# A change to a kernel

A Trainium2 kernel in raw Bass. Each change is traced through the code before it is run; then its result is given, and at the end why.

## The inputs

From the reference program:

~~~python
kernel_name = 'mk_seq_preln_d1_jaxref_r8_ab4b14'
~~~

The reference program's inputs, by name, type and shape:

~~~text
L0_attn_x: float32 [4, 1024, 128]
L0_attn_Wq: float32 [128, 128]
L0_attn_Wk: float32 [128, 128]
L0_attn_Wv: float32 [128, 128]
L0_attn_Wo: float32 [128, 128]
L0_attn_W_down_kv: float32 [128, 32]
L0_attn_W_up_k: float32 [32, 128]
L0_attn_W_up_v: float32 [32, 128]
L0_ffn_kernel: bfloat16 [128, 128]
L0_ffn_input_scale: float32 [1]
L0_ffn_kernel_scale: float32 [1]
L0_ffn_bias: bfloat16 [128]
~~~

## The kernel

This version passes the check below. Parts that the changes do not touch are left out, as marked.

~~~python
import concourse.bass as bass
from concourse import mybir
from contextlib import ExitStack
F32 = mybir.dt.float32
BF16 = mybir.dt.bfloat16
I32 = mybir.dt.int32
ALU = mybir.AluOpType
ACT = mybir.ActivationFunctionType
AX = mybir.AxisListType
B, S, D = 4, 1024, 128
H, HD = 16, 8
DL = 32
P = 128
NT = B * S // P
NB = S // P
HG = 4
G = H // HG
CH = 512
VW = HD + 1
SCALE = 1.0 / (float(D) ** 0.5 + 1e-8)
CLAMP = 10000.0
EPS = 1e-5
SCORE_BOUND = 40.0
VALUE_BOUND = 1e16
NORM_LIMIT = (SCORE_BOUND / SCALE) ** 2 / 1.02
PLUS, MINUS = range(2)
NEG, POS = range(2)
NAN_SCALE = 3.0e38 / (464.0 * 464.0)
TABLE = 2 * S - P
PARTS = 3
PRODUCTS = 8
STAGED = 4
STORED = 3
KL = S // 2
KP = S - 2 * P
KN = 2 * KP
def key_cols(v, kc):
    at = KP + (kc - 2) * P if v == 1 else KL + kc * P if kc < 2 else (kc - 2) * P
    return slice(at, at + P)
PIECES = ("early keys", "early queries", "late keys", "late queries")
FIRST_PIECES = ("early queries -", "early keys -", "early queries +", "early keys", "late keys", "late queries")
def pieces_made(b, piece):
    if b == 0:
        return FIRST_PIECES.index(piece) + 1
    return len(FIRST_PIECES) + len(PIECES) * (b - 1) + PIECES.index(piece) + 1
def pieces_out(b, which):
    return 2 * b + (1 if b > 0 else 0)
RSQRT_MAGIC = float(0x5F3759DF)
UNITS = 2 * B
QUADS = UNITS * G * NB
SLOTS = 2 * QUADS
UNIT_QUADS = G * NB
STREAM = 2 * UNIT_QUADS
RING = 4
F32_GROUPS = 1
FIRST_ORDER = (0, 1, 2, 3, 4, 5, 6, 7)
SECOND_ORDER = (4, 5, 6, 7, 2, 3, 0, 1)
ORDERS = [tuple(4 * ((_qh + _i) % 2) + _i // 2 for _i in range(NB)) for _qh in range(2)]
WORK, PV = 7, 6
def place_of(quad):
    unit, rest = divmod(quad, UNIT_QUADS)
    g, i = divmod(rest, NB)
    return unit, g, (ORDERS[unit % 2] if quad >= 2 * NB else SECOND_ORDER if quad >= NB else FIRST_ORDER)[i]
def variant(quad):
    unit, _, kc = place_of(quad)
    r = kc - 4 * (unit % 2)
    if r < 0 or r > 3:
        return (PLUS if r < 0 else MINUS), None
    if r < 2:
        return PLUS, (0, (r + 1) * P, (1 - r) * P)
    return MINUS, (r * P, CH, 2 * P)
FIXED = [0]
for _s in range(SLOTS):
    FIXED.append(FIXED[-1] + (variant(_s // 2)[1] is not None))
FIRST_VALUES = 1
JOBS = [(FIRST_VALUES, "v", 0), (3, "v", 1), (10, "q", 1), (22, "n", 0)]
def is_shared(unit):
    return unit // 2 < B - 1
TAIL_ROWS = [28 if not is_shared(_u) else 34 if _u % 2 else 30 for _u in range(UNITS)]
TAIL_PRODUCTS = [30 if not is_shared(_u) else 36 if _u % 2 else 34 for _u in range(UNITS)]
# ... lines 81 to 92 left out
LOOPED_UNITS = 2 * B
JOB_ORDER = [(_k, _i) for _, _k, _i in JOBS] + [(_k, UNITS + _n) for _n in range(LOOPED_UNITS) for _k in ("proj", "xqT", "y")]
PE_SIDE = {_q: (_k, _i) for _q, _k, _i in JOBS}
DVE_SIDE = {_q + (_q > FIRST_VALUES): (_k, _i) for _q, _k, _i in JOBS}
def build(nc, x, wq, wkT, wvT, wo, wd, wuk, wuv, w8, s_in, s_k, bias, decay_rows, decay_table,
          const_cols, out, qt_dram, kt_dram, qp_dram, kp_dram):
    with ExitStack() as ctx:
        def sb(name, shape, dt=F32):
            return ctx.enter_context(nc.sbuf_tensor(name, shape, dt))
        def sem(name):
            return ctx.enter_context(nc.semaphore(name))
        X = sb("X", [P, 2, NB, D])
# ... lines 105 to 115 left out
        V = sb("V", [P, NT, H, VW])
        probs = sb("probs", [P, RING, HG, CH])
        decay = sb("decay", [P, 2, S])
        pv_out = sb("pv_out", [P, 2, CH])
        o_raw = sb("o_raw", [P, 2, CH])
# ... lines 121 to 123 left out
        OT = sb("OT", [P, 2, CH])
# ... lines 125 to 155 left out
        mv = sb("mv", [P, NB, 2])
        rs = sb("rs", [P, 3, NB])
        stats2 = sb("stats2", [P, 4, 6])
        mv2 = sb("mv2", [P, 4, 2])
        rs2 = sb("rs2", [P, 3, 4])
        tops = sb("tops", [P, 2, B])
        tops_T = sb("tops_T", [B, 2 * P])
        oks = sb("oks", [P, 8])
        ones = sb("ones", [P, 1])
        factors = sb("factors", [1, 2 * S])
        one_row = sb("one_row", [1, P])
        eps = sb("eps", [P, 1])
        unread = sb("unread", [P, 3])
        flag = sb("flag", [1, 1], I32)
        gen = probs[:, :, :, :].rearrange("p r j n -> p (r j n)")
        g_clip, g_dec_s, g_p, g_pT_s = [gen[:, i * S:(i + 1) * S] for i in range(4)]
        g_otok = gen[:, 4 * S:5 * S]
        gen_k = Qs[:, :, :, :, :, :].rearrange("p g t h v n -> p (g t h v n)").bitcast(F32)
        g_table_s = gen_k[:, 0:TABLE]
        g_q, g_k = gen_k[0:HD, 2 * S:3 * S], gen_k[0:HD, 3 * S:4 * S]
        ps = ctx.enter_context(nc.psum_tensor("ps", [P, 8, CH], F32))
# ... lines 177 to 179 left out
        x_in = [sem(f"x_in{b}") for b in range(B)]
        x_quarter = [sem(f"x_quarter{i}") for i in range(2)]
        w_in = sem("w_in")
        eye_in = sem("eye_in")
        fold_in = sem("fold_in")
        wq_in = sem("wq_in")
        factors_in = sem("factors_in")
        factors_ps = sem("factors_ps")
        decay_ready = sem("decay_ready")
        const_in = sem("const_in")
        late_in = sem("late_in")
        dve_step = sem("dve_step")
        pool_step = sem("pool_step")
        tiles_clear = sem("tiles_clear")
        fold_pe = sem("fold_pe")
        fold_act = sem("fold_act")
        v_ones = sem("v_ones")
        stats_ready = sem("stats_ready")
        var_ready = sem("var_ready")
# ... lines 199 to 224 left out
        qk_done = sem("qk_done")
# ... lines 226 to 255 left out
        def halves(name, whole):
            return (sem(name), 1), (whole, UNITS)
# ... lines 258 to 264 left out
        LAST = UNITS - 1
        HALF = CH // 2
# ... lines 267 to 280 left out
        g_norm = sem("g_norm")
        g_otr = sem("g_otr")
        def emptied(kind, i):
            if kind in ("T", "q", "k", "v"):
                return {"T": xnT_ready, "q": q_sb, "k": k_sb, "v": v_sb}[kind], i + 1
            if kind in ("sp", "proj", "xqT", "y"):
                return {"sp": ot_ready, "proj": x1_ready, "xqT": xqT_ready, "y": y_ready}[kind], i + 1
            return {"turn": turned, "n": tops_ready, "flags": oks_ready, "flag": flag_ready}[kind], i + 1
        first_rows, second_rows = slice(0, 4), slice(4, NB)
        FACTOR_BANKS = (1, 2, 3, 5)
        block = ctx.enter_context(nc.Block())
        def rows(unit):
            return slice(unit * CH, (unit + 1) * CH)
        @block.sync
        def _(sp):
            x_t = x.rearrange("(t p) d -> p t d", p=P)
            def load_x(b):
                sp.dma_start(X[:, b % 2, :, :], x_t[:, b * NB:(b + 1) * NB, :]).then_inc(x_in[b], 16)
            sp.dma_start(X[:, 0, 0:2, :], x_t[:, 0:2, :]).then_inc(x_quarter[0], 16)
            sp.dma_start(X[:, 0, 4:NB, :], x_t[:, 4:NB, :]).then_inc(x_in[0], 16)
            sp.dma_start(factors[:, :], decay_rows[:, :]).then_inc(factors_in, 16)
            sp.dma_start(eye[:, :], const_cols[:, 0:P]).then_inc(eye_in, 16)
            sp.dma_start(wq_s[:, :], wq[:, :]).then_inc(wq_in, 16)
            sp.wait_ge(fold_in, 48)
            sp.dma_start(consts[:, :], const_cols[:, P:6 * P + 32 + HD + G]).then_inc(const_in, 16)
            sp.wait_ge(const_in, 16)
            load_x(1)
            sp.dma_start(bias_s[:, :], bias.broadcast_to([P, D])).then_inc(late_in, 16)
            sp.dma_start(scales[:, 0:1], s_in.broadcast_to([P, 1])).then_inc(late_in, 16)
            sp.dma_start(scales[:, 1:2], s_k.broadcast_to([P, 1])).then_inc(late_in, 16)
            def store_keys(b, piece, to, at):
                n = to.stop - to.start
                sp.wait_ge(parts_ready, pieces_made(b, piece))
                for j in range(STORED):
                    rows = slice(PARTS * j, min(PARTS * j + PARTS, PRODUCTS))
                    sp.dma_start(kp_dram[b, :, rows, to], parts[:, 0, j:j + 1, at:at + n]
                                 .broadcast_to([P, rows.stop - rows.start, n])).then_inc(parts_out[0], 16)
            def store_queries(b, piece, qh, signs=slice(0, 2)):
                sp.wait_ge(parts_ready, pieces_made(b, piece))
                cols = slice(signs.start * CH, signs.stop * CH)
                for j in range(STORED):
                    rows = slice(PARTS * j, min(PARTS * j + PARTS, PRODUCTS))
                    sp.dma_start(qp_dram[b, :, rows, qh * S + cols.start:qh * S + cols.stop],
                                 parts[:, 1, 0:rows.stop - rows.start, cols]).then_inc(parts_out[1], 16)
            def load_keys(b, g, cols, count):
                for i in range(2):
                    heads = slice(32 * i + HD * g, 32 * i + HD * g + HD)
                    k_rows = kp_dram[b].rearrange("(t p) r n -> p r t n", t=2)[heads, :, :, :]
                    sp.dma_start(Ks[64 * i:64 * i + 64, g, :, cols],
                                 k_rows.rearrange("d r t n -> (d r) t n")[:, :, cols]).then_inc(count, 16)
            def load_queries(b, g, halves, count):
                cols = slice(halves.start * S, halves.stop * S)
                for i in range(2):
                    heads = slice(32 * i + HD * g, 32 * i + HD * g + HD)
                    q_rows = qp_dram[b].rearrange("(t p) r n -> p r t n", t=2)[heads, :, :, :]
                    sp.dma_start(Qs[64 * i:64 * i + 64, g, :, halves, :, :].rearrange("p t h v n -> p t (h v n)"),
                                 q_rows.rearrange("d r t n -> (d r) t n")[:, :, cols]).then_inc(count, 16)
            def load_first_queries(g, v, count):
                for i in range(2):
                    heads = slice(32 * i + HD * g, 32 * i + HD * g + HD)
                    q_rows = qp_dram[0].rearrange("(t p) r n -> p r t n", t=2)[heads, :, :, :]
                    sp.dma_start(Qs[64 * i:64 * i + 64, g, :, 0, v, :],
                                 q_rows.rearrange("d r t n -> (d r) t n")[:, :, v * CH:(v + 1) * CH]).then_inc(count, 16)
            def stage(b, g):
                for which in range(2):
                    sp.wait_ge(parts_out[which], 16 * STORED * pieces_out(b + 1, which))
                load_keys(b, g, slice(0, KN), stage_in[g])
                load_queries(b, g, slice(0, 2), stage_in[g])
            def store_qk(b):
                cols = slice(b * S, (b + 1) * S)
                sp.wait_ge(k_sb, 2 * b + 2)
                sp.dma_start(kt_dram[:, cols], kT[:, :]).then_inc(kt_out, 16)
                sp.wait_ge(q_sb, 2 * b + 2)
                sp.dma_start(qt_dram[:, cols], qT[:, :]).then_inc(qt_out, 16)
            def load_x1(unit):
                if unit >= 2:
                    sp.wait_ge(stored[unit % 2], 16 * (unit // 2))
                sp.dma_start(X1[:, unit % 2, :].rearrange("p (t d) -> p t d", d=D),
                             x[rows(unit % UNITS), :].rearrange("(t p) d -> p t d", p=P)).then_inc(x1_in[unit % 2], 16)
            def store_result(unit):
                sp.wait_ge(res_ready, unit + 1)
                sp.dma_start(out[rows(unit % UNITS), :].rearrange("(t p) d -> p t d", p=P),
                             X1[:, unit % 2, :].rearrange("p (t d) -> p t d", d=D)).then_inc(stored[unit % 2], 16)
            def gather(group):
                unit, g = divmod(group, G)
                sp.wait_ge(pv_copied, group + 1)
                for j in range(HG):
                    h = HG * j + g
                    sp.dma_start(den[HD * h:HD * h + HD, unit % 2, :],
                                 pv_out[32 * j + HD:32 * j + HD + 1, group % 2, :].rearrange("p (c t) -> p c t", c=HD)
                                 ).then_inc(moved[group % 2], 16)
                    sp.dma_start(o_raw[HD * h:HD * h + HD, unit % 2, :],
                                 pv_out[32 * j:32 * j + HD, group % 2, :]).then_inc(moved[group % 2], 16)
# ... lines 374 to 387 left out
            def late_pieces(g):
                if g == 0:
                    store_keys(0, "late keys", slice(0, KL), 0)
                    store_qk(0)
                elif g == 1:
                    store_queries(0, "late queries", 1)
                    for first in range(F32_GROUPS):
                        stage(0, first)
                    for later in range(F32_GROUPS, G):
                        load_keys(0, later, slice(0, KL), stage_late[later])
                        load_queries(0, later, slice(1, 2), stage_late[later])
# ... lines 399 to 454 left out
        def _(pool):
            steps = [0]
            def chain(ins):
                steps[0] += 1
                ins.then_inc(pool_step, 1)
                pool.wait_ge(pool_step, steps[0])
            nc.gpsimd.memset(V[:, :, :, HD:VW], 1.0).then_inc(v_ones, 1)
            def inverse_std(moments, r):
                var, y, y2 = [r[:, k, :] for k in range(3)]
                chain(nc.gpsimd.tensor_scalar(var, moments[:, :, 1], EPS, None, ALU.add))
                chain(nc.gpsimd.tensor_scalar(y.bitcast(I32), var.bitcast(I32), -0.5, RSQRT_MAGIC, ALU.mult, ALU.add))
                for _ in range(3):
                    chain(nc.gpsimd.tensor_tensor(y2, y, y, ALU.mult))
                    chain(nc.gpsimd.tensor_tensor(y2, y2, var, ALU.mult))
                    chain(nc.gpsimd.tensor_scalar(y2, y2, -0.5, 1.5, ALU.mult, ALU.add))
                    chain(nc.gpsimd.tensor_tensor(y, y, y2, ALU.mult))
            def normalise(b):
                pool.wait_ge(stats_ready, b + 1)
                inverse_std(mv, rs)
                for half in range(2):
                    tiles = slice(4 * half, 4 * half + 4)
                    x4 = X[:, b % 2, tiles, :]
                    mean = mv[:, tiles, 0:1].broadcast_to([P, 4, D])
                    istd = rs[:, 1, tiles].rearrange("p (t o) -> p t o", o=1).broadcast_to([P, 4, D])
                    chain(nc.gpsimd.tensor_tensor(x4, x4, mean, ALU.subtract))
                    nc.gpsimd.tensor_tensor(x4, x4, istd, ALU.mult).then_inc(xn_ready[half], 1)
            def decayed_keys(v, cols, at):
                n = cols.stop - cols.start
                chain(nc.gpsimd.tensor_tensor(rest[:, at:at + n], kT[:, cols], decay[:, 1 - v, cols], ALU.mult))
            def decayed_queries(qh):
                cols = slice(qh * CH, (qh + 1) * CH)
                q2 = qT[:, cols].rearrange("p (o n) -> p o n", o=1).broadcast_to([P, 2, CH])
                chain(nc.gpsimd.tensor_tensor(rest.rearrange("p (v n) -> p v n", v=2), q2, decay[:, :, cols], ALU.mult))
            def split(which, n, at):
                r = rest[:, 0:n]
                to = [parts[:, which, k, at:at + n] for k in range(PARTS)]
                chain(nc.gpsimd.tensor_copy(to[0], r))
                chain(nc.gpsimd.tensor_tensor(r, r, to[0], ALU.subtract))
                chain(nc.gpsimd.tensor_copy(to[1], r))
                chain(nc.gpsimd.tensor_tensor(to[2], r, to[1], ALU.subtract))
                pool.sem_inc(parts_ready, 1)
            def split_queries_of_first_group(v):
                r, q = sq[:, 1, v * CH:(v + 1) * CH], Q0[:, v, :]
                to = [parts[:, 1, k, v * CH:(v + 1) * CH] for k in range(PARTS)]
                chain(nc.gpsimd.tensor_copy(to[0], q))
                chain(nc.gpsimd.tensor_tensor(r, q, to[0], ALU.subtract))
                chain(nc.gpsimd.tensor_copy(to[1], r))
                chain(nc.gpsimd.tensor_tensor(to[2], r, to[1], ALU.subtract))
                pool.sem_inc(parts_ready, 1)
            def stored_before(b, which, more):
                pool.wait_ge(parts_out[which], 16 * STORED * (pieces_out(b, which) + more))
            def early_parts(b):
                pool.wait_ge(k_sb, 2 * b + 2)
                pool.wait_ge(n_ps, b)
                stored_before(b, 0, 0)
                decayed_keys(PLUS, slice(0, 2 * P), 0)
                decayed_keys(MINUS, slice(2 * P, S), 2 * P)
                split(0, S, 0)
                pool.wait_ge(q_sb, 2 * b + 1)
                stored_before(b, 1, 0)
                decayed_queries(0)
                split(1, S, 0)
            def late_keys(b):
                stored_before(b, 0, 1)
                decayed_keys(PLUS, slice(2 * P, KP), 0)
                split(0, KL, 0)
            def late_queries(b):
                pool.wait_ge(q_sb, 2 * b + 2)
                stored_before(b, 1, 2 if b == 0 else 1)
                decayed_queries(1)
                split(1, S, 0)
            def squares(b):
                nc.gpsimd.tensor_tensor(sq[:, 0, :], qT[:, :], qT[:, :], ALU.mult)
                nc.gpsimd.tensor_tensor(sq[:, 1, :], kT[:, :], kT[:, :], ALU.mult).then_inc(sq_ready, 1)
            def to_grid(unit):
                pool.wait_ge(magic_ready, unit + 1)
                chain(nc.gpsimd.tensor_tensor(xs[:, :], xs[:, :], magic[:, :], ALU.add))
                nc.gpsimd.tensor_tensor(xs[:, :], xs[:, :], magic[:, :], ALU.subtract).then_inc(rounded, 1)
            def rows_istd(unit):
                pool.wait_ge(moments_ready, unit + 1)
                inverse_std(mv2, rs2)
                pool.sem_inc(istd_ready, 1)
            def result(unit):
                own = X1[:, unit % 2, :]
                y3 = yb[:, :].rearrange("p (t d) -> p t d", d=D)
                pool.wait_ge(y_ready, unit + 1)
                chain(nc.gpsimd.tensor_tensor(y3, y3, bias_s[:, :].rearrange("p (o d) -> p o d", o=1)
                                              .broadcast_to([P, 4, D]), ALU.add))
                nc.gpsimd.tensor_tensor(own, own, yb[:, :], ALU.add).then_inc(res_ready, 1)
            pool.wait_ge(q0_ready, 2)
            split_queries_of_first_group(MINUS)
            pool.wait_ge(decay_ready, 4)
            pool.wait_ge(k_sb, 2)
            decayed_keys(MINUS, slice(CH, S), 0)
            split(0, CH, 0)
            split_queries_of_first_group(PLUS)
            decayed_keys(PLUS, slice(0, 2 * P), 0)
            decayed_keys(MINUS, slice(2 * P, CH), 2 * P)
            split(0, CH, CH)
            late_keys(0)
            normalise(1)
            late_queries(0)
            squares(0)
            for b in range(B):
                if 0 < b < B - 1:
                    normalise(b + 1)
                if b > 0:
                    result(2 * b - 2)
                    rows_istd(2 * b - 1)
# ... lines 564 to 575 left out
            result(UNITS - 2)
            pool.wait_ge(flag_ready, 1)
            general = pool.value_load(flag[0:1, 0:1], min_val=0, max_val=1)
            with pool.If(general > 0):
                for unit in range(UNITS, 2 * UNITS):
                    rows_istd(unit)
                    to_grid(unit)
                    result(unit)
            with pool.Else():
                pool.nop()
        @block.scalar
        def _(act):
            act.dma_start(X[:, 0, 2:4, :], x.rearrange("(t p) d -> p t d", p=P)[:, 2:4, :]).then_inc(x_quarter[1], 16)
            act.dma_start(wkT_s[:, :], wkT[:, :]).then_inc(w_in, 16)
            act.dma_start(wvT_s[:, :], wvT[:, :]).then_inc(w_in, 16)
            for dst, src in ((wd_s, wd), (wuk_s, wuk), (wuv_s, wuv)):
                act.dma_start(dst[:, :], src[:, :]).then_inc(fold_in, 16)
            def deviation(n, moments, r):
                act.wait_ge(var_ready, n + 1)
                nc.scalar.activation(r[:, 0, :], moments[:, :, 1], ACT.Sqrt, bias=eps[:, :]).then_inc(std_ready, 1)
            act.wait_ge(tiles_clear, 1)
            nc.scalar.activation(unread[:, 0:1], ones[:, :], ACT.Sqrt)
            def spread_factors(half):
                for v in range(2):
                    act.wait_ge(factors_ps, 2 * half + v + 1)
                    nc.scalar.copy(decay[:, v, half * CH:(half + 1) * CH], ps[:, FACTOR_BANKS[2 * half + v], :]
                                   ).then_inc(decay_ready, 1)
            deviation(0, mv[:, first_rows, :], rs[:, :, first_rows])
            spread_factors(0)
            act.wait_ge(fold_pe, 1)
            nc.scalar.copy(wdown_T[:, :], ps[0:DL, 7, 0:D]).then_inc(fold_act, 1)
            act.wait_ge(fold_pe, 2)
            nc.scalar.copy(wk_eff[:, :], ps[:, 6, 0:D]).then_inc(fold_act, 1)
            nc.scalar.copy(wv_eff[:, :], ps[:, 6, D:2 * D]).then_inc(fold_act, 1)
            deviation(1, mv[:, second_rows, :], rs[:, :, second_rows])
            act.wait_ge(tr_ps, 1)
            nc.scalar.copy(xnT[:, 0:CH], ps[:, 4, :]).then_inc(xnT_ready, 1)
            spread_factors(1)
            nc.scalar.activation(unread[:, 1:2], ones[:, :], ACT.Exp, scale=SCALE)
            act.dma_start(wo_s[:, :], wo[:, :]).then_inc(late_in, 16)
            act.dma_start(w8_s[:, :], w8[:, :]).then_inc(late_in, 16)
            act.wait_ge(km0_ready, 2)
            nc.scalar.copy(kT[:, 0:CH], ps[:, 5, :]).then_inc(k_sb, 1)
            act.wait_ge(tr_ps, 2)
            nc.scalar.copy(xnT[:, CH:S], ps[:, 7, :]).then_inc(xnT_ready, 1)
            act.wait_ge(q0_ready, 2)
            nc.scalar.copy(qT[:, 0:CH], ps[:, 6, :]).then_inc(q_sb, 1)
            def second_keys():
                act.wait_ge(km0_ready, 3)
                nc.scalar.copy(kT[:, CH:S], ps[:, 6, :]).then_inc(k_sb, 1)
            for s in range(SLOTS):
                quad, jp = divmod(s, 2)
# ... lines 628 to 633 left out
                bank = 2 * (s % 3)
                nc.scalar.activation(probs[:, quad % RING, 2 * jp:2 * jp + 2, :].rearrange("p j n -> p (j n)"),
                                     ps_all[:, bank * CH:(bank + 2) * CH], ACT.Exp, scale=SCALE).then_inc(exp_done, 1)
                if s == 1:
                    second_keys()
            nc.scalar.activation(unread[:, 2:3], ones[:, :], ACT.Sqrt)
            for half in range(2):
                act.wait_ge(back_ps, half + 1)
                nc.scalar.copy(OT[:, LAST % 2, half_cols[half]], ps[:, 2 + half, 0:HALF]).then_inc(ot_halves[half][0], 1)
            deviation(2, mv2, rs2)
            for half in range(2):
# ... lines 645 to 647 left out
            for half in range(2):
                act.wait_ge(*xqT_ps_halves[half])
                nc.scalar.copy(xqT[:, half_cols[half]],
                               ps[:, 6 + half, :].bitcast(BF16)[:, 0:HALF]).then_inc(xqT_halves[half][0], 1)
            act.wait_ge(flag_ready, 1)
            general = act.value_load(flag[0:1, 0:1], min_val=0, max_val=1)
            with act.If(general > 0):
                for b in range(B):
# ... lines 656 to 659 left out
                    for half in range(2):
                        act.wait_ge(g_otr, 2 * b + half + 1)
                        nc.scalar.copy(OT[:, half, :], ps[:, half, :]).then_inc(ot_ready, 1)
            with act.Else():
                act.nop()
        @block.tensor
        def _(pe):
            def keep_busy(times):
                for _ in range(times):
                    nc.tensor.matmul(ps[:, 0, :], xn2[:, 0:P], xn2[:, :], start=True, stop=True)
            def spread_factors(half):
                for v in range(2):
                    at = v * S + half * CH
                    nc.tensor.matmul(ps[:, FACTOR_BANKS[2 * half + v], :], one_row[:, :], factors[:, at:at + CH],
                                     start=True, stop=True).then_inc(factors_ps, 1)
            pe.wait_ge(tiles_clear, 1)
            keep_busy(8)
            pe.wait_ge(factors_in, 16)
            spread_factors(0)
            pe.wait_ge(w_in, 32)
            pe.wait_ge(fold_in, 48)
            nc.tensor.matmul(ps[0:DL, 7, 0:D], wd_s[:, :], wkT_s[:, :], start=True, stop=False)
            nc.tensor.matmul(ps[0:DL, 7, 0:D], wd_s[:, :], wvT_s[:, :], start=False, stop=True).then_inc(fold_pe, 1)
            keep_busy(2)
            pe.wait_ge(fold_act, 1)
            nc.tensor.matmul(ps[:, 6, 0:D], wdown_T[:, :], wuk_s[:, :], start=True, stop=True)
            nc.tensor.matmul(ps[:, 6, D:2 * D], wdown_T[:, :], wuv_s[:, :], start=True, stop=True).then_inc(fold_pe, 1)
            def transpose_x(n, bank):
                b, half = divmod(n, 2)
                pe.wait_ge(xn_ready[half], b + 1)
                for t in range(4):
                    last = nc.tensor.transpose(bank[:, t * P:(t + 1) * P], X[:, b % 2, 4 * half + t, :], eye[:, :])
                last.then_inc(tr_ps, 1)
            def project_k(n, bank):
                cols = slice(n % 2 * CH, n % 2 * CH + CH)
                pe.wait_ge(xnT_ready, n + 1)
                nc.tensor.matmul(bank, wk_eff[:, :], xnT[:, cols], start=True, stop=True).then_inc(k_ps, 1)
            def project_q(n, bank):
                cols = slice(n % 2 * CH, n % 2 * CH + CH)
                nc.tensor.matmul(bank, wq_s[:, :], xnT[:, cols], start=True, stop=True).then_inc(q_ps, 1)
            def project_v(n, bank):
                for t in range(4):
                    at = n % 2 * CH + t * P
                    last = nc.tensor.matmul(bank[:, t * P:(t + 1) * P], xnT[:, at:at + P], wv_eff[:, :],
                                            start=True, stop=True)
                last.then_inc(v_ps, 1)
            def head_norms(b, bank):
                pe.wait_ge(sq_ready, b + 1)
                for a in range(2):
                    for half in range(2):
                        at = 64 * a + 32 * half
                        last = nc.tensor.matmul(bank[at:at + 32, :], hsum, sq[:, a, half * CH:(half + 1) * CH],
                                                start=True, stop=True)
                last.then_inc(n_ps, 1)
            def turn_tops(bank):
                for a in range(2):
                    last = nc.tensor.transpose(bank[0:B, a * P:(a + 1) * P], tops[:, a, :], eye[:, :])
                last.then_inc(flags_ps, 1)
            def sum_oks(bank):
                nc.tensor.matmul(bank[0:1, 0:1], oks[:, 0:1], ones[:, :], start=True, stop=True).then_inc(flag_ps, 1)
            def spread_sums(unit, bank):
                pe.wait_ge(spread, unit + 1)
                nc.tensor.matmul(bank, same_head, wide[:, :], start=True, stop=True).then_inc(spread_ps, 1)
            def project_o(unit, bank):
                pe.wait_ge(ot_ready, unit + 1)
                for t in range(4):
                    last = nc.tensor.matmul(bank[:, t * P:(t + 1) * P], OT[:, unit % 2, t * P:(t + 1) * P], wo_s[:, :],
                                            start=True, stop=True)
                last.then_inc(proj_ps, 1)
            def transpose_xq(unit):
                pe.wait_ge(xq_ready, unit + 1)
                for t in range(4):
                    last = nc.tensor.transpose(work16[:, t * P:(t + 1) * P], xn2[:, t * P:(t + 1) * P], eye16[:, :])
                last.then_inc(xqT_ps, 1)
            def multiply(unit, bank):
                for t in range(4):
                    last = nc.tensor.matmul(bank[:, t * P:(t + 1) * P], xqT[:, t * P:(t + 1) * P], kq[:, :],
                                            start=True, stop=True)
                last.then_inc(y_ps, 1)
            def turn_group(g, bank, tiles):
                for t in tiles:
                    last = nc.tensor.transpose(bank[:, t * P:t * P + 96 + VW],
                                               pv_out[0:96 + VW, (LAST * G + g) % 2, t * P:(t + 1) * P],
                                               eye[0:96 + VW, 0:96 + VW])
                last.then_inc(turn_ps, 1)
# ... lines 745 to 768 left out
                elif kind == "proj":
                    project_o(i, work)
                elif kind == "xqT":
                    transpose_xq(i)
                else:
                    multiply(i, work)
            pe.wait_ge(eye_in, 16)
            transpose_x(0, ps[:, 4, :])
            pe.wait_ge(wq_in, 16)
            spread_factors(1)
            pe.wait_ge(xnT_ready, 1)
            project_q(0, ps[:, 6, :])
            pe.wait_ge(fold_act, 3)
            pe.wait_ge(decay_ready, 4)
            project_k(0, ps[:, 5, :])
            transpose_x(1, ps[:, 7, :])
            def second_keys():
                pe.wait_ge(q_sb, 1)
                project_k(1, ps[:, 6, :])
            def qk(s):
                quad, jp = divmod(s, 2)
                unit, g, kc = place_of(quad)
                v, b, qh = variant(quad)[0], unit // 2, unit % 2
                for i in range(2):
                    bank = ps[:, 2 * (s % 3) + i, :]
                    if quad < F32_GROUPS * NB:
                        group = slice(32 * (2 * jp + i), 32 * (2 * jp + i) + 32)
                        last = nc.tensor.matmul(bank, K0[group, g, kc * P:(kc + 1) * P], Q0[group, v, :],
                                                start=True, stop=True)
                    else:
                        half = slice(64 * i, 64 * i + 64)
                        last = nc.tensor.matmul(bank, Ks[half, g, jp, key_cols(v, kc)],
                                                Qs[half, g, jp, qh, v, :], start=True, stop=True)
                last.then_inc(qk_done, 1)
            def weigh(quad):
# ... lines 804 to 812 left out
                for j in range(HG):
                    last = nc.tensor.matmul(pv[32 * j:32 * j + VW, :], V[:, unit // 2 * NB + kc, HG * j + g, :],
                                            probs[:, quad % RING, j, :], start=i == 0, stop=i == NB - 1)
                last.then_inc(pv_done, 1)
            for quad in range(QUADS):
# ... lines 818 to 821 left out
                    pe.wait_ge(q0_ready, 1 + variant(quad)[0])
                    pe.wait_ge(km0_ready, 1 if kc < 2 else 2 if kc < 4 else 3)
                elif quad % NB == 0:
                    pe.wait_ge(stage_in[g], 16 * STAGED * (b + 1))
                    if unit == 1 and g >= F32_GROUPS:
                        pe.wait_ge(stage_late[g], 16 * STAGED)
                elif quad == NB + 4:
                    pe.wait_ge(stage_more, 16 * STAGED)
                for s in (2 * quad, 2 * quad + 1):
                    if s == 2:
                        pe.wait_ge(k_sb, 1)
                    if not in_f32:
                        pe.wait_ge(exp_done, s - 2)
                    elif quad > 0:
                        pe.wait_ge(exp_done, 2 * quad - 1)
                    qk(s)
                    if quad >= 2 and s % 2 == in_f32:
                        weigh(quad - 2)
                if quad in PE_SIDE:
# ... lines 841 to 854 left out
            for half in range(2):
                pe.wait_ge(turned, G + half)
                for t in pairs[half]:
                    last = nc.tensor.transpose(ps[:, 2 + half, t % 2 * P:t % 2 * P + P], o_tok[:, t, :], eye[:, :])
                last.then_inc(back_ps, 1)
            for half in range(2):
                pe.wait_ge(*ot_halves[half])
                for t in pairs[half]:
                    last = nc.tensor.matmul(ps[:, 4 + half, t % 2 * P:t % 2 * P + P], OT[:, LAST % 2, t * P:(t + 1) * P],
                                            wo_s[:, :], start=True, stop=True)
                last.then_inc(proj_halves[half][0], 1)
            for half in range(2):
# ... lines 867 to 869 left out
                for t in pairs[half]:
                    last = nc.tensor.transpose(ps[:, 6 + half, :].bitcast(BF16)[:, t % 2 * P:t % 2 * P + P],
                                               xn2[:, t * P:(t + 1) * P], eye16[:, :])
                last.then_inc(xqT_ps_halves[half][0], 1)
                pe.wait_ge(*xqT_halves[half])
                for t in pairs[half]:
                    last = nc.tensor.matmul(ps[:, half, t % 2 * P:t % 2 * P + P], xqT[:, t * P:(t + 1) * P], kq[:, :],
                                            start=True, stop=True)
                last.then_inc(y_ps_halves[half][0], 1)
            pe.wait_ge(flag_ready, 1)
            general = pe.value_load(flag[0:1, 0:1], min_val=0, max_val=1)
            with pe.If(general > 0):
                for b in range(B):
                    with pe.Fori(0, H) as h:
                        i = b * H + h
                        pe.wait_ge(g_in, 32 * (i + 1))
                        for t in range(NB):
                            n = i * NB + t
                            pe.wait_ge(g_scores_free, n + 1)
                            for half in range(2):
                                last = nc.tensor.matmul(ps[:, half, :], g_q[:, t * P:(t + 1) * P],
                                                        g_k[:, half * CH:(half + 1) * CH], start=True, stop=True)
                            last.then_inc(g_scores, 1)
# ... lines 893 to 916 left out
        def _(dve):
            steps = [0]
            def step(ins):
                steps[0] += 1
                ins.then_inc(dve_step, 1)
            def settle():
                dve.wait_ge(dve_step, steps[0])
            def invert_deviation(n, moments, r):
                t, y, var = [r[:, k, :] for k in range(3)]
                step(nc.vector.tensor_scalar(var, moments[:, :, 1], EPS, None, ALU.add))
                dve.wait_ge(std_ready, n + 1)
                step(nc.vector.reciprocal(y, t))
                settle()
                step(nc.vector.tensor_tensor(t, y, y, ALU.mult))
                settle()
                step(nc.vector.scalar_tensor_tensor(out=t, in0=t, scalar=-0.5, in1=var, op0=ALU.mult, op1=ALU.mult))
                settle()
                step(nc.vector.scalar_tensor_tensor(out=y, in0=t, scalar=1.5, in1=y, op0=ALU.add, op1=ALU.mult))
                settle()
            def tile_stats(b, tiles):
                for t in tiles:
                    step(nc.vector.bn_stats(stats[:, t, :], X[:, b % 2, t, :]))
            def tile_moments(tiles):
                settle()
                for t in tiles:
                    step(nc.vector.bn_aggr(mv[:, t, :], stats[:, t, :]))
# ... lines 943 to 947 left out
            def normalise_first(tiles):
                for t in tiles:
                    last = nc.vector.tensor_scalar(X[:, 0, t, :], X[:, 0, t, :], mv[:, t, 0:1], rs[:, 1, t:t + 1],
                                                   ALU.subtract, ALU.mult)
                return last
# ... lines 953 to 968 left out
            def first_keys(g, v, cols, src):
                return nc.vector.scalar_tensor_tensor(out=K0[:, g, cols], in0=src, scalar=rows_of[g],
                                                      in1=decay[:, 1 - v, cols], op0=ALU.mult, op1=ALU.mult)
            def first_queries(v, src):
                nc.vector.tensor_tensor(Q0[:, v, :], src, decay[:, v, 0:CH], ALU.mult).then_inc(q0_ready, 1)
            dve.wait_ge(decay_ready, 2)
            dve.wait_ge(const_in, 16)
            dve.wait_ge(q_ps, 1)
# ... lines 977 to 1011 left out
            def fix(s):
                quad = s // 2
                _, span = variant(quad)
                if span is None:
                    return
                lo, hi, at = span
                bank = 2 * (s % 3)
                own = ps[:, bank:bank + 2, lo:hi]
                factors = consts[:, at:at + hi - lo].rearrange("p (o n) -> p o n", o=1).broadcast_to([P, 2, hi - lo])
                dve.wait_ge(qk_done, s + 1)
                nc.vector.tensor_tensor(own, own, factors, ALU.mult).then_inc(fixed, 1)
            def copy_pv(group):
                dve.wait_ge(pv_done, NB * (group + 1))
                if group >= LAST * G + 2:
                    dve.wait_ge(turn_ps, group - LAST * G - 1)
                elif group >= 2:
                    dve.wait_ge(moved[group % 2], 16 * 2 * HG * (group // 2))
                nc.vector.tensor_copy(pv_out[0:96 + VW, group % 2, :], pv[0:96 + VW, :]).then_inc(pv_copied, 1)
            def invert_sums(unit):
                for i in range(2):
                    dve.wait_ge(moved[i], 16 * 2 * HG * 2 * (unit + 1))
                step(nc.vector.reciprocal(rec[:, :], den[:, unit % 2, :]))
            def widen_sums(unit):
                settle()
                if unit > 0:
                    dve.wait_ge(spread_ps, unit)
                nc.vector.tensor_tensor(wide[:, :].rearrange("p (c t) -> p c t", c=HD),
                                        rec[:, :].rearrange("p (o t) -> p o t", o=1).broadcast_to([P, HD, CH // HD]),
                                        place.rearrange("p (c o) -> p c o", o=1).broadcast_to([P, HD, CH // HD]),
                                        ALU.mult).then_inc(spread, 1)
            def divide_by_sums(unit):
                dve.wait_ge(spread_ps, unit + 1)
                nc.vector.tensor_tensor(OT[:, unit % 2, :], o_raw[:, unit % 2, :], work, ALU.mult).then_inc(ot_ready, 1)
            def residual(unit):
                own = X1[:, unit % 2, :]
                dve.wait_ge(x1_in[unit % 2], 16 * (unit // 2 + 1))
                dve.wait_ge(proj_ps, unit + 1)
                nc.vector.tensor_tensor(own, work, own, ALU.add).then_inc(x1_ready, 1)
            def row_stats(unit):
                dve.wait_ge(x1_ready, unit + 1)
                for t in range(4):
                    step(nc.vector.bn_stats(stats2[:, t, :], X1[:, unit % 2, t * D:(t + 1) * D]))
            def row_moments():
                settle()
                for t in range(4):
                    step(nc.vector.bn_aggr(mv2[:, t, :], stats2[:, t, :]))
                settle()
            def normalise_rows(unit, tiles):
                dve.wait_ge(istd_ready, unit + 1)
                for t in tiles:
                    step(nc.vector.tensor_scalar(xn2[:, t * D:(t + 1) * D], X1[:, unit % 2, t * D:(t + 1) * D],
                                                 mv2[:, t, 0:1], rs2[:, 1, t:t + 1], ALU.subtract, ALU.mult))
            def divide_rows():
                settle()
                step(nc.vector.tensor_scalar(xs[:, :], xn2[:, :], rscales[:, 0:1], None, ALU.mult))
            def grid_of_rows(i):
                settle()
                if i == 0:
                    step(nc.vector.tensor_scalar(magic[:, :].bitcast(I32), xs[:, :].bitcast(I32), 0x7F800000, None,
                                                 ALU.bitwise_and))
                else:
                    nc.vector.tensor_scalar(magic[:, :], magic[:, :], 2.0 ** -6, 1.5 * 2.0 ** 20, ALU.max,
                                            ALU.mult).then_inc(magic_ready, 1)
            def quantise(unit, i):
                if i == 0:
                    dve.wait_ge(rounded, unit + 1)
                    step(nc.vector.scalar_tensor_tensor(out=magic[:, :], in0=xs[:, :], scalar=NAN_SCALE, in1=xs[:, :],
                                                        op0=ALU.mult, op1=ALU.mult))
                else:
                    settle()
                    nc.vector.scalar_tensor_tensor(out=xn2[:, :], in0=magic[:, :], scalar=0.0, in1=xs[:, :], op0=ALU.mult,
                                                   op1=ALU.add).then_inc(xq_ready, 1)
            def divide_rows_by_sums(g, bank, tiles, count):
                rows = bank.rearrange("p (t j r) -> p t j r", t=4, j=HG)[:, tiles, :, 0:VW]
                n = tiles.stop - tiles.start
                dve.wait_ge(turn_ps, count)
                step(nc.vector.reciprocal(rec_tok[:, tiles, :], rows[:, :, :, HD]))
                settle()
                heads = o_tok[:, tiles, :].rearrange("p t (j g d) -> p t j g d", j=HG, g=G)[:, :, :, g, :]
                nc.vector.tensor_tensor(heads, rows[:, :, :, 0:HD],
                                        rec_tok[:, tiles, :].rearrange("p t (j o) -> p t j o", o=1)
                                        .broadcast_to([P, n, HG, HD]), ALU.mult).then_inc(turned, 1)
            def empty_work(kind, i):
                half = i % 2
# ... lines 1096 to 1193 left out
                    quantise(unit, 1)
            def lateness(unit):
                return 0 if not is_shared(unit) else 1 + unit % 2
            for quad in range(QUADS):
                unit, at = divmod(quad, UNIT_QUADS)
                b = unit // 2
                fix(2 * quad)
                fix(2 * quad + 1)
                if quad == 0:
                    dve.wait_ge(decay_ready, 4)
                    dve.wait_ge(k_ps, 2)
                    first_keys(0, MINUS, slice(CH, S), ps[:, 6, :]).then_inc(km0_ready, 1)
                if quad % NB == 1 and quad > NB:
                    copy_pv(quad // NB - 1)
                if quad in DVE_SIDE:
                    empty_work(*DVE_SIDE[quad])
                if b < B - 1:
                    prepare_rows(b + 1, quad % STREAM)
                if b < B - 2:
# ... lines 1213 to 1217 left out
            def finish(unit):
                residual(unit)
                for at in range(13, 28):
                    tail(unit, at, 0)
                empty_work("xqT", unit)
                empty_work("y", unit)
# ... lines 1224 to 1311 left out
_INS = ['L0_attn_x', 'L0_attn_Wq', 'L0_attn_Wk', 'L0_attn_Wv', 'L0_attn_Wo', 'L0_attn_W_down_kv', 'L0_attn_W_up_k',
        'L0_attn_W_up_v', 'L0_ffn_kernel', 'L0_ffn_input_scale', 'L0_ffn_kernel_scale', 'L0_ffn_bias']
_TURNED = ('L0_attn_Wk', 'L0_attn_Wv')
# ... lines 1315 to 1330 left out
def kernel(**inputs):
# ... lines 1332 to 1345 left out
    args = [nc.dram_tensor(n, a.shape, mybir.dt.from_np(a.dtype), kind="ExternalInput").ap() for n, a in arrays.items()]
    out = nc.dram_tensor("out", (B * S, D), F32, kind="ExternalOutput").ap()
    qt_dram = nc.dram_tensor("qt_dram", (P, B * S), F32, kind="Internal").ap()
    kt_dram = nc.dram_tensor("kt_dram", (P, B * S), F32, kind="Internal").ap()
    qp_dram = nc.dram_tensor("qp_dram", (B, P, PRODUCTS, 2 * S), BF16, kind="Internal").ap()
    kp_dram = nc.dram_tensor("kp_dram", (B, P, PRODUCTS, KN), BF16, kind="Internal").ap()
# ... lines 1352 to 1355 left out
~~~

## The check

Each version is built for the chip and then run in the instruction-level simulator with its race detector on. The run must end, and the outputs must be finite and agree with the reference within bounds. A version can fail by a data race, a semaphore race, a deadlock, NaN or inf, wrong values, a read of memory that it has not written, or a refusal by the build. The simulator fills memory that was never written with NaN and refuses most reads of bytes that still belong to an earlier tile. The race detector takes semaphore waits and drains, with what follows from them, as order. Queue order serves between TensorE's matmuls and transposes, except in the row-tile case below; on another engine it does not order a compute instruction's write after an earlier compute instruction's read, whatever the distance. It also counts as data races, when nothing orders them, two engines on one PSUM bank and 32-partition quadrant, reads included; two matmuls from different row tiles of one tiling mode into one bank and quadrant; and two Pool instructions in which different Q7 cores both read or both write the same 16 partitions, the cores being counted from each operand's start partition. A wait on an engine's compute instruction covers its earlier compute instructions. Most reads of SBUF or PSUM bytes last written under another tensor's name are refused, padding included.

## Change 1, to the kernel above

~~~diff
--- before.py
+++ after.py
@@ -162,7 +162,7 @@
         tops_T = sb("tops_T", [B, 2 * P])
         oks = sb("oks", [P, 8])
         ones = sb("ones", [P, 1])
-        factors = sb("factors", [1, 2 * S])
+        factors = probs[0:1, 3, :, :].rearrange("p j n -> p (j n)")
         one_row = sb("one_row", [1, P])
         eps = sb("eps", [P, 1])
         unread = sb("unread", [P, 3])
@@ -186,6 +186,7 @@
         factors_in = sem("factors_in")
         factors_ps = sem("factors_ps")
         decay_ready = sem("decay_ready")
+        decay_in = sem("decay_in")
         const_in = sem("const_in")
         late_in = sem("late_in")
         dve_step = sem("dve_step")
@@ -287,7 +288,7 @@
                 return {"sp": ot_ready, "proj": x1_ready, "xqT": xqT_ready, "y": y_ready}[kind], i + 1
             return {"turn": turned, "n": tops_ready, "flags": oks_ready, "flag": flag_ready}[kind], i + 1
         first_rows, second_rows = slice(0, 4), slice(4, NB)
-        FACTOR_BANKS = (1, 2, 3, 5)
+        FACTORS = ((0, 0), (1, 0), (0, 1))
         block = ctx.enter_context(nc.Block())
         def rows(unit):
             return slice(unit * CH, (unit + 1) * CH)
@@ -303,6 +304,7 @@
             sp.dma_start(wq_s[:, :], wq[:, :]).then_inc(wq_in, 16)
             sp.wait_ge(fold_in, 48)
             sp.dma_start(consts[:, :], const_cols[:, P:6 * P + 32 + HD + G]).then_inc(const_in, 16)
+            sp.dma_start(decay[:, 1, CH:S], decay_rows[:, S + CH:2 * S].broadcast_to([P, CH])).then_inc(decay_in, 16)
             sp.wait_ge(const_in, 16)
             load_x(1)
             sp.dma_start(bias_s[:, :], bias.broadcast_to([P, D])).then_inc(late_in, 16)
@@ -543,7 +545,7 @@
                 nc.gpsimd.tensor_tensor(own, own, yb[:, :], ALU.add).then_inc(res_ready, 1)
             pool.wait_ge(q0_ready, 2)
             split_queries_of_first_group(MINUS)
-            pool.wait_ge(decay_ready, 4)
+            pool.wait_ge(decay_ready, 3)
             pool.wait_ge(k_sb, 2)
             decayed_keys(MINUS, slice(CH, S), 0)
             split(0, CH, 0)
@@ -551,6 +553,7 @@
             decayed_keys(PLUS, slice(0, 2 * P), 0)
             decayed_keys(MINUS, slice(2 * P, CH), 2 * P)
             split(0, CH, CH)
+            pool.wait_ge(decay_in, 16)
             late_keys(0)
             normalise(1)
             late_queries(0)
@@ -595,13 +598,13 @@
                 nc.scalar.activation(r[:, 0, :], moments[:, :, 1], ACT.Sqrt, bias=eps[:, :]).then_inc(std_ready, 1)
             act.wait_ge(tiles_clear, 1)
             nc.scalar.activation(unread[:, 0:1], ones[:, :], ACT.Sqrt)
-            def spread_factors(half):
-                for v in range(2):
-                    act.wait_ge(factors_ps, 2 * half + v + 1)
-                    nc.scalar.copy(decay[:, v, half * CH:(half + 1) * CH], ps[:, FACTOR_BANKS[2 * half + v], :]
-                                   ).then_inc(decay_ready, 1)
+            def spread_factors(i):
+                v, half = FACTORS[i]
+                act.wait_ge(factors_ps, i + 1)
+                nc.scalar.copy(decay[:, v, half * CH:(half + 1) * CH], ps[:, 1 + i, :]).then_inc(decay_ready, 1)
             deviation(0, mv[:, first_rows, :], rs[:, :, first_rows])
             spread_factors(0)
+            spread_factors(1)
             act.wait_ge(fold_pe, 1)
             nc.scalar.copy(wdown_T[:, :], ps[0:DL, 7, 0:D]).then_inc(fold_act, 1)
             act.wait_ge(fold_pe, 2)
@@ -610,7 +613,7 @@
             deviation(1, mv[:, second_rows, :], rs[:, :, second_rows])
             act.wait_ge(tr_ps, 1)
             nc.scalar.copy(xnT[:, 0:CH], ps[:, 4, :]).then_inc(xnT_ready, 1)
-            spread_factors(1)
+            spread_factors(2)
             nc.scalar.activation(unread[:, 1:2], ones[:, :], ACT.Exp, scale=SCALE)
             act.dma_start(wo_s[:, :], wo[:, :]).then_inc(late_in, 16)
             act.dma_start(w8_s[:, :], w8[:, :]).then_inc(late_in, 16)
@@ -667,20 +670,20 @@
             def keep_busy(times):
                 for _ in range(times):
                     nc.tensor.matmul(ps[:, 0, :], xn2[:, 0:P], xn2[:, :], start=True, stop=True)
-            def spread_factors(half):
-                for v in range(2):
-                    at = v * S + half * CH
-                    nc.tensor.matmul(ps[:, FACTOR_BANKS[2 * half + v], :], one_row[:, :], factors[:, at:at + CH],
-                                     start=True, stop=True).then_inc(factors_ps, 1)
+            def spread_factors(i):
+                at = FACTORS[i][0] * S + FACTORS[i][1] * CH
+                nc.tensor.matmul(ps[:, 1 + i, :], one_row[:, :], factors[:, at:at + CH], start=True,
+                                 stop=True).then_inc(factors_ps, 1)
             pe.wait_ge(tiles_clear, 1)
             keep_busy(8)
             pe.wait_ge(factors_in, 16)
             spread_factors(0)
+            spread_factors(1)
             pe.wait_ge(w_in, 32)
             pe.wait_ge(fold_in, 48)
             nc.tensor.matmul(ps[0:DL, 7, 0:D], wd_s[:, :], wkT_s[:, :], start=True, stop=False)
             nc.tensor.matmul(ps[0:DL, 7, 0:D], wd_s[:, :], wvT_s[:, :], start=False, stop=True).then_inc(fold_pe, 1)
-            keep_busy(2)
+            spread_factors(2)
             pe.wait_ge(fold_act, 1)
             nc.tensor.matmul(ps[:, 6, 0:D], wdown_T[:, :], wuk_s[:, :], start=True, stop=True)
             nc.tensor.matmul(ps[:, 6, D:2 * D], wdown_T[:, :], wuv_s[:, :], start=True, stop=True).then_inc(fold_pe, 1)
@@ -775,11 +778,9 @@
             pe.wait_ge(eye_in, 16)
             transpose_x(0, ps[:, 4, :])
             pe.wait_ge(wq_in, 16)
-            spread_factors(1)
             pe.wait_ge(xnT_ready, 1)
             project_q(0, ps[:, 6, :])
             pe.wait_ge(fold_act, 3)
-            pe.wait_ge(decay_ready, 4)
             project_k(0, ps[:, 5, :])
             transpose_x(1, ps[:, 7, :])
             def second_keys():
@@ -828,6 +829,8 @@
                 elif quad == NB + 4:
                     pe.wait_ge(stage_more, 16 * STAGED)
                 for s in (2 * quad, 2 * quad + 1):
+                    if s == 1:
+                        pe.wait_ge(decay_ready, 3)
                     if s == 2:
                         pe.wait_ge(k_sb, 1)
                     if not in_f32:
@@ -1200,7 +1203,7 @@
                 fix(2 * quad)
                 fix(2 * quad + 1)
                 if quad == 0:
-                    dve.wait_ge(decay_ready, 4)
+                    dve.wait_ge(decay_ready, 3)
                     dve.wait_ge(k_ps, 2)
                     first_keys(0, MINUS, slice(CH, S), ps[:, 6, :]).then_inc(km0_ready, 1)
                 if quad % NB == 1 and quad > NB:
~~~

### Trace

1. The hunks, in order.
 - `factors` becomes a view of `probs[0:1, 3, :, :]` instead of its own `[1, 2*S]` tensor.
 - New semaphore `decay_in`.
 - `FACTOR_BANKS = (1, 2, 3, 5)` is replaced by `FACTORS = ((0,0),(1,0),(0,1))`, with bank `1 + i`.
 - SP gains a broadcast DMA into `decay[:, 1, CH:S]`, raising `decay_in` by 16.
 - Pool waits for `decay_ready` 3 instead of 4, and for `decay_in` 16 before `late_keys(0)`.
 - ACT copies factors 0 and 1 early, and factor 2 after the first `xnT` copy.
 - PE issues factors 0 and 1, then the fold pair, then factor 2 in place of `keep_busy(2)`. The later `spread_factors(1)` and `wait_ge(decay_ready, 4)` go.
 - PE waits for `decay_ready` 3 at `s == 1`.
 - DVE waits for `decay_ready` 3 at quad 0.

2. Shape of the new view: `probs` is `[P, 4, 4, 512]`. Index 3 of the ring leaves `[1, 4, 512]`, which rearranges to `[1, 2048]`, equal to `2 * S`. Slices `at:at + CH` use at = 0, 1024 and 512, all inside. `one_row` and `factors` both start at partition 0, so the matmul's K=1 operands line up. SBUF use shrinks.

3. Who else touches ring slot 3 early? ACT writes `probs[:, quad % RING, ...]`, so slot 3 is first written at quad 3 (s = 6 and 7). Before the slot loop, ACT has executed `act.wait_ge(factors_ps, 3)` for i = 2, so all three PE reads of `factors` are complete. PE read them after `pe.wait_ge(factors_in, 16)`, so the DMA write is ordered too. `weigh(3)` reads slot 3 only after exponentials have overwritten partition 0 as well. The name remains `probs` throughout, so no cross-name read arises. `gen` also uses `probs`, but for the general branch behind `flag_ready`. Initial clears are in lines left out; no printed line clears `probs`.

4. Contents of `decay`. The old code filled (0,0), (1,0), (0,1), (1,1) through PSUM. Now i = 0 gives `decay[:, 0, 0:512]`, i = 1 gives `decay[:, 1, 0:512]` and i = 2 gives `decay[:, 0, 512:1024]`. The DMA source `decay_rows[:, S + CH:2 * S]` is 1536:2048, exactly the row v = 1, second half. A source may repeat, per the Trainium skill's page "DMA: Bandwidth & Descriptors"; the destination names each element once. Shape `[1, 512]` broadcast to `[128, 512]` matches the destination. Values match the former multiplication by ones.

5. Pool readers of the DMA part: `decayed_keys(v, cols, ...)` reads `decay[:, 1 - v, cols]`.
 - `decayed_keys(MINUS, slice(CH, S), 0)` reads row 0, 512:1024, which is the third increment; the wait is 3.
 - `decayed_keys(PLUS, slice(0, 256))` reads row 1, first half.
 - `decayed_keys(MINUS, slice(256, 512))` reads row 0, first half.
 - `late_keys(0)` reads row 1, 256:768, which crosses into the DMA part, and `pool.wait_ge(decay_in, 16)` is just ahead of it.
 - `late_queries(0)` and every later batch follow that wait.
 
 One DMA alone raises `decay_in`, and 16 is its full count, so the wait means the data landed.

6. DVE readers: the prologue waits for `decay_ready` 2, which still means both first halves. `first_queries` reads `decay[:, v, 0:CH]`. At quad 0, `first_keys(0, MINUS, slice(CH, S), ...)` reads row 0, second half, and waits for 3. Could a left-out call in 977 to 1011 read row 1's second half? With F32_GROUPS = 1 only unit 0's first group uses K0. Its variant is PLUS for kc 0 and 1 and MINUS from kc 2 on, and the second key half waits for `k_ps` 2 at quad 0. PLUS keys therefore need columns 0:256 only. This leaves no need for the DMA part on DVE.

7. Does the removed `pe.wait_ge(decay_ready, 4)` leave bank 5 exposed? It protected ACT's factor read of bank 5 from `project_k(0, ps[:, 5, :])`. Banks 1 + i are 1, 2 and 3, so bank 5 now has no earlier user. `transpose_x(1, ps[:, 7, :])` follows `fold_act` 3, which covers ACT's read of bank 7. `project_q(0)` on bank 6 follows `xnT_ready` 1, issued by ACT after its bank 6 copies.

8. Bank 1 against `qk(0)`, which writes banks 0 and 1: PE needs `q0_ready` and `km0_ready` for quad 0 (kc = 0, PLUS). `q0_ready` comes from DVE instructions after `dve.wait_ge(decay_ready, 2)`, so ACT's copies of banks 1 and 2 are done. PE's row tile change from the K=1 spread (row 0) to rows 32:64 in bank 1 is ordered through the same chain, since ACT waited for the spread itself. Bank 0 had `keep_busy(8)` only, earlier than spreads whose completion the chain covers.

9. Banks 2 and 3 against `qk(1)`: 2 * (1 % 3) + i gives 2 and 3, with row tiles 64 and 96. Bank 3 is read by ACT for i = 2, and the spread wrote it from row tile 0. The new `if s == 1: pe.wait_ge(decay_ready, 3)` stands before `qk(1)`, so both ACT's read and the spread write are complete. For `qk(2)`, banks 4 and 5 need `xnT_ready` 1 and `k_sb` 1; both stand, and `k_sb` 1 follows ACT's `km0_ready` 2, which covers DVE's prologue key reads of bank 5.

10. Can any wait fail to be met? `decay_ready` now totals 3; every printed wait is 2 or 3. `factors_ps` totals 3 and ACT waits 1, 2, 3. ACT performs copies 0 and 1, then `fold_pe` 1. PE supplies that increment before spread 2 and waits for nothing between fold and spread 2. PE then waits for `fold_act` 1, which ACT can produce. ACT's spread 2 needs `factors_ps` 3 and `tr_ps` 1, both from PE before its slot loop, so the `s == 1` wait resolves. DVE's `fix(1)` waits for `qk_done` 2, and ACT's path to the third factor needs nothing from that fix. No cycle appears.

11. Semaphore race check: `decay_ready` increments come from ACT alone in queue order, and copy i = 2 is the third. `decay_in` has a single producer. `const_in` is still 16 from one DMA, so the inserted DMA does not disturb `sp.wait_ge(const_in, 16)`.

12. Does removing `keep_busy(2)` drop any data? It wrote only bank 0 with `start=True`, with no increment, and `qk(0)` overwrites that bank. Spread 2 lies between the completed fold group in bank 7 and the next matmuls into bank 6, so no open accumulation is touched in bank 3.

13. Weighing: no hazard follows from the printed lines. The riskiest access is PE's write of bank 3 in `qk(1)` after ACT's late factor read, closed by `pe.wait_ge(decay_ready, 3)`. Next is the Pool read of 512:768 of row 1, closed by `decay_in` 16. The remaining uncertainty is in left-out prologue lines. The forecast is a pass.

Verdict before the run: it passes the check (chance of passing: 90 in 100).

### Result

The version passed the check. It also gave the right result on a Trainium2 chip.

## Why change 1 passed

A near version failed with a data race:

~~~text
PsumBankConflict: PSUM bank conflict (core 0): PE WRITE(ps) and the earlier Activation READ(ps) both use PSUM bank 3, partitions 0-31, and nothing orders them: the earlier instruction is Activation instruction #16 and engine PE is only synchronized with Activation instructions through #15.
Prior Instruction I-1668 : ACT TensorCopy wait:S[factors_ps]>=3 out=[dt.float32@decay_set+512:[[2048, 128], [1, 512]]] in=[dt.float32@ps_set+1536:[[4096, 128], [1, 512]]]  update:S[decay_ready]++1
[cut]
~~~

From that version to this one:

~~~diff
--- before.py
+++ after.py
@@ -830,4 +830,6 @@
                     pe.wait_ge(stage_more, 16 * STAGED)
                 for s in (2 * quad, 2 * quad + 1):
+                    if s == 1:
+                        pe.wait_ge(decay_ready, 3)
                     if s == 2:
                         pe.wait_ge(k_sb, 1)
~~~

The place most exposed is PSUM bank 3. ACT's third factor copy reads `ps[:, 1 + i, :]` with i = 2, which is bank 3, and `qk(1)` writes banks 2 and 3, since `2 * (s % 3) + i` gives 2 and 3 at s = 1. The change removed `pe.wait_ge(decay_ready, 4)` from ahead of `project_k(0, ps[:, 5, :])`, and that wait had covered all four factor copies, bank 3's among them. In its place stands, before `qk(1)`, `if s == 1:` with `pe.wait_ge(decay_ready, 3)`.

The near version differs by those two lines alone. Its message names a PE write and an ACT read of bank 3, partitions 0-31. The ACT instruction waits for `factors_ps` 3, writes decay at offset 512 and raises `decay_ready`: it is copy i = 2. PE was synchronized with ACT only through #15, the instruction before it. The first `xnT` copy, on which PE waits, precedes that read in ACT's order and so cannot cover it.

The rule is in the check and in the Trainium skill's page "PSUM — Partial Sum Buffer": two engines on one bank and quadrant need an order between them. The message prints no PE instruction, but the write is `qk(1)`: it is the only bank 3 write between the place of the added wait and `pe.wait_ge(k_sb, 1)` at s = 2, and that wait covers copy i = 2, which comes earlier in ACT's order. This version passed in the simulator and gave the right result on a chip.

The trace in hindsight. The forecast was right. Step 9 decided it: bank 3, the late ACT read and the wait at `s == 1`. Step 7 says `project_q(0)` follows `xnT_ready` 1, "issued by ACT after its bank 6 copies"; the two fold copies of bank 6 do precede it, so this holds. Step 3 rested on left-out lines for initial clears, step 6 for the DVE prologue's key calls, step 8 for the DVE calls that raise `q0_ready`, and step 9 for the DVE lines that raise `km0_ready`; step 13 says so of the prologue only. The pass settles these doubts for the checker, and the chip run gave right values.

To carry over. When a change removes one engine's wait on a count that covered several PSUM reads, list every bank those reads touched and find, for each, the wait that now precedes the next write by another engine; a wait on an earlier instruction of the reading engine does not cover a later read.
